# A change to a kernel

A Trainium2 kernel in raw Bass. Each change is traced through the code before it is run; then its result is given, and at the end why.

## The inputs

From the reference program:

~~~python
kernel_name = 'mk_dlrm_tower_d1_rec_r8_547c8e'
~~~

The reference program's inputs, by name, type and shape:

~~~text
r_bottom_output: float32 [512, 128]
ids: int32 [512, 26]
tbl_0: float32 [125000, 128]
tbl_1: float32 [1000, 128]
tbl_2: float32 [1000, 128]
tbl_3: float32 [12500, 128]
tbl_4: float32 [1000, 128]
tbl_5: float32 [12500, 128]
tbl_6: float32 [12500, 128]
tbl_7: float32 [12500, 128]
tbl_8: float32 [1250, 128]
tbl_9: float32 [12500, 128]
tbl_10: float32 [12500, 128]
tbl_11: float32 [12500, 128]
tbl_12: float32 [1250, 128]
tbl_13: float32 [1250, 128]
tbl_14: float32 [12500, 128]
tbl_15: float32 [1250, 128]
tbl_16: float32 [1000, 128]
tbl_17: float32 [1000, 128]
tbl_18: float32 [1000, 128]
tbl_19: float32 [1250, 128]
tbl_20: float32 [1000, 128]
tbl_21: float32 [1000, 128]
tbl_22: float32 [1250, 128]
tbl_23: float32 [1250, 128]
tbl_24: float32 [1000, 128]
tbl_25: float32 [1000, 128]
W_top1: float32 [479, 512]
b_top1: float32 [512]
W_top2: float32 [512, 256]
b_top2: float32 [256]
W_top3: float32 [256, 1]
~~~

## The kernel

This version passes the check below. Lines that stand in the diff are not repeated here, as marked.

~~~python
from contextlib import ExitStack
import concourse.bass as bass
from concourse import mybir
F32 = mybir.dt.float32
F32R = mybir.dt.float32r
I32 = mybir.dt.int32
ALU = mybir.AluOpType
ACT = mybir.ActivationFunctionType
B = 512
D = 128
TABLES = 26
NF = TABLES + 1
LANES = 128
TILES = B // LANES
Q = 4
QP = 32
FP = 28
U = LANES // Q
LOOKED_UP = [1, 2, 4, 8, 16, 17, 12, 18, 20, 13, 21, 24, 15, 25]
LONG = [8, 12, 13, 15]
NL = len(LOOKED_UP)
GATHERED = [i for i in range(TABLES) if i not in LOOKED_UP]
NG = len(GATHERED)
# ... lines 24 to 30 stand in the diff
MAX_KC = max(KCS)
MAX_HALF = MAX_KC // 2
SPREAD = 112
DELTAS = NF // 2
ZG = 9
ZC = NF // ZG
ZK = ZG * DELTAS
H1, H2 = 512, 256
M1, M2 = H1 // 128, H2 // 128
UNIT = 16
# ... lines 41 to 54 stand in the diff
    return KCS[1] if LOOKED_UP[j] in LONG else KCS[0]
def row_column(j, c):
# ... lines 57 to 64 stand in the diff
            order.append(("compare", j + 1, 0))
# ... lines 66 to 87 stand in the diff
    ctx = ExitStack()
    with ctx:
        def sb(name, shape, dt=F32):
# ... lines 91 to 99 stand in the diff
        bot = sb("bot", [128, B])
        rows = sb("rows", [128, TILES, NG, D])
        emb = sb("emb", [128, TILES, LANES, FP])
        z = sb("z", [128, NF * DELTAS])
        zt = sb("zt", [ZK, 2, ZC, LANES])
        h1 = sb("h1", [128, 2, M1, LANES])
        h2 = sb("h2", [128, 2, M2, LANES])
        y = sb("y", [1, B])
        raw = sb("raw", [KP, RAW_RING, MAX_KC * D])
        hi = sb("hi", [KP, HL_RING, MAX_KC * D], F32R)
        lo = sb("lo", [KP, HL_RING, MAX_KC * D], F32R)
        far = sb("far", [KP, 2, B])
        ids_b = sb("ids_b", [128, ID_RING, B], I32)
        onehot = sb("onehot", [KP, OH_RING, MAX_HALF, B], F32R)
        row_i = sb("row_i", [KP, sum(KCS)], I32)
        row_f = sb("row_f", [KP, sum(KCS)])
        scrap = sb("scrap", [KP, 1])
        neg_row = sb("neg_row", [KP, sum(KCS)])
        ident = sb("ident", [128, 128])
        idle = sb("idle", [128, IDLE])
        w1z = sb("w1z", [ZK, ZC, H1])
        w1b = sb("w1b", [128, H1])
        w2_sb = sb("w2_sb", [128, M1, H2])
        w3_sb = sb("w3_sb", [128, M2])
# ... lines 124 to 136 stand in the diff
        out_done = sem("out_done")
        ident_set = sem("ident_set")
        ones_set = sem("ones_set")
        row_set = sem("row_set")
# ... lines 141 to 149 stand in the diff
        oh_used = sem("oh_used")
        turned = sem("turned")
        emb_look = sem("emb_look")
        emb_bot = sem("emb_bot")
        emb_turned = sem("emb_turned")
        gram_done = sem("gram_done")
        cut_act = sem("cut_act")
        cut_dve = sem("cut_dve")
        pairs_ready = sem("pairs_ready")
        z_ready = sem("z_ready")
        pairs_done = sem("pairs_done")
        zt_ready = sem("zt_ready")
        l1_done = sem("l1_done")
        h1_act = sem("h1_act")
        h1_dve = sem("h1_dve")
        l2_done = sem("l2_done")
        h2_act = sem("h2_act")
        h2_dve = sem("h2_dve")
        l3_done = sem("l3_done")
        y_ready = sem("y_ready")
        block = ctx.enter_context(nc.Block())
        @block.sync
        def _(sp):
# ... lines 173 to 179 stand in the diff
                table = tables[LOOKED_UP[j]].rearrange("(p k) d -> p (k d)", k=chunks(j))
# ... lines 181 to 189 stand in the diff
                if j >= RAW_RING:
                    sp.wait_ge(lo_ready, 2 * (j - RAW_RING + 1))
                load_rows(j, 0, chunks(j), raw_in[j % RAW_RING])
                if j == NL // 2:
                    sp.dma_start(bot[:], bottom).then_inc(bot_in, 16)
            sp.dma_start(w1z[:], w1[0:ZC * ZK, :].rearrange("(c k) n -> k c n", c=ZC)).then_inc(w_in, 16)
            sp.dma_start(w1b[:], w1[ZC * ZK:, :]).then_inc(w_in, 16)
            sp.dma_start(w2_sb[:], w2.rearrange("(c k) n -> k c n", c=M1)).then_inc(w_in, 16)
            sp.dma_start(w3_sb[:], w3).then_inc(w_in, 16)
            sp.dma_start(b1_sb[:], b1).then_inc(w_in, 16)
            sp.dma_start(b2_sb[:], b2).then_inc(w_in, 16)
            for t in range(TILES):
                sp.wait_ge(y_ready, t + 1)
                sp.dma_start(out[t * LANES:(t + 1) * LANES, :].rearrange("b o -> o b"),
                             y[:, t * LANES:(t + 1) * LANES]).then_inc(out_done, 16)
            sp.wait_ge(out_done, 16 * TILES)
        @block.gpsimd
        def _(pool):
            for a, n in ((0, KCS[0]), (KCS[0], KCS[1])):
                nc.gpsimd.iota(row_i[:, a:a + n], pattern=[[1, n]], base=0, channel_multiplier=n).then_inc(row_set, 1)
            pool.wait_ge(ones_set, 1)
            nc.gpsimd.affine_select(out=ident[:], in_=ident[:], compare_op=ALU.is_equal, fill=0.0, base=0,
                                    pattern=[[-1, 128]], channel_multiplier=1).then_inc(ident_set, 1)
            pool.wait_ge(ids_in, 16)
            for t in range(TILES):
                for g, slots in enumerate(GROUPS):
                    for slot in slots:
                        n = NG * t + slot - 1
                        if n:
                            nc.gpsimd.memset(idle[:], 0.0).then_inc(apart, 1)
                            pool.wait_ge(apart, n)
                        table = GATHERED[slot - 1]
                        col = t * TABLES + table
                        nc.gpsimd.indirect_dma_start(
                            out=rows[:, t, slot - 1, :], out_offset=None, in_=tables[table],
                            in_offset=bass.IndirectOffsetOnAxis(ap=ids_sb[:, col:col + 1], axis=0),
                        ).then_inc(rows_in[t][g], 16)
        @block.scalar
        def _(act):
            def split(j, half=0):
                if j >= HL_RING:
                    act.wait_ge(oh_used, 2 * (j - HL_RING + 1))
                if j == 0:
                    each = chunks(0) // 2 * D
                    act.wait_ge(raw_in[0] if half else first_raw_in, 32)
                    part = slice(half * each, (half + 1) * each)
                    nc.scalar.copy(hi[:, 0, part], raw[:, 0, part]).then_inc(hi_ready, 1)
                    return
                act.wait_ge(raw_in[j % RAW_RING], 32 * (j // RAW_RING + 1))
                nc.scalar.copy(hi[:, j % HL_RING, 0:chunks(j) * D], raw[:, j % RAW_RING, 0:chunks(j) * D]
                               ).then_inc(hi_ready, 2)
            act.dma_start(ids_sb[:], ids).then_inc(ids_in, 16)
# ... lines 242 to 277 stand in the diff
                    if t == NL - 2:
                        act.wait_ge(bot_in, 16)
                        nc.scalar.copy(emb[:, :, :, 0].rearrange("d t (u q) -> d t q u", q=Q),
                                       bot[:].rearrange("d (t q u) -> d t q u", t=TILES, q=Q)).then_inc(emb_bot, 1)
                elif step == "turn":
                    act.wait_ge(turned, turn_count(t, part))
                    b = bank(step, t, part)
                    slots = GROUPS[part]
                    n = len(slots)
                    nc.scalar.copy(emb[:, t, :, slots[0]:slots[0] + n],
                                   ring[:, b, 0:n * LANES].rearrange("d (p f) -> d p f", f=n)
                                   ).then_inc(emb_turned, 1)
                elif step == "gram":
                    if part != STEPS // UNITS - 1:
                        continue
                    if t >= 2:
# ... lines 294 to 300 stand in the diff
                        act.wait_ge(l1_done, 2 * (t - 1))
                    act.wait_ge(pairs_done, t + 1)
                    b = bank(step, t)
                    nc.scalar.copy(zt[:, t % 2, :, :], ring[0:ZK, b, 0:ZC * LANES].rearrange("k (c p) -> k c p", c=ZC)
                                   ).then_inc(zt_ready, 1)
                elif step == "l1":
                    if t == 0:
                        act.wait_ge(w_in, 16 * 6)
                    if t >= 2:
# ... lines 310 to 320 stand in the diff
                        act.wait_ge(l3_done, t - 1)
                    if part == 1:
                        continue
                    b = bank(step, t, 0)
                    act.wait_ge(l2_done, M2 * t + 1)
                    nc.scalar.activation(h2[:, t % 2, 0, :], ring[:, b, 0:LANES], ACT.Relu,
                                         bias=b2_sb[:, 0:1]).then_inc(h2_act, 1)
                elif step == "l3":
                    b = bank(step, t)
                    act.wait_ge(l3_done, t + 1)
                    nc.scalar.copy(y[0:1, t * LANES:(t + 1) * LANES], ring[0:1, b, 0:LANES]).then_inc(y_ready, 1)
        @block.vector
        def _(dve):
            nc.vector.memset(ident[:], 1.0).then_inc(ones_set, 1)
# ... lines 335 to 370 stand in the diff
                    if t >= 2:
# ... lines 372 to 378 stand in the diff
                    if t:
                        dve.wait_ge(z_ready, t)
                    nc.vector.transpose(pairs[:, 0:NF - 1, :], gram[:, t % 2, 1:NF, :]).then_inc(pairs_ready, 1)
                    nc.vector.transpose(pairs[:, NF - 1:, :], gram[:, t % 2, 0:DELTAS, :]).then_inc(pairs_ready, 1)
                    dve.wait_ge(pairs_ready, 2 * (t + 1))
                    if t:
                        dve.wait_ge(pairs_done, t)
                    start = pairs[:, 0, 0:1]
                    picked = bass.AP(start.tensor, start.offset, [list(start.ap[0]), [QP + 1, NF], [QP, DELTAS]])
                    nc.vector.tensor_copy(z[:].rearrange("p (g e) -> p g e", g=NF), picked).then_inc(z_ready, 1)
                elif step == "l1":
                    if t == 0:
                        dve.wait_ge(w_in, 16 * 6)
                    if t >= 2:
# ... lines 393 to 402 stand in the diff
                        dve.wait_ge(l3_done, t - 1)
                    if part == 0:
                        continue
                    b = bank(step, t, 1)
                    dve.wait_ge(l2_done, M2 * t + 2)
                    nc.vector.tensor_scalar(h2[:, t % 2, 1, :], ring[:, b, 0:LANES],
                                            b2_sb[:, 1:2], 0.0, ALU.add, ALU.max).then_inc(h2_dve, 1)
# ... lines 410 to 450 stand in the diff
                        pe.wait_ge(hi_ready, n + 1)
                        for part_of in (hi, lo):
                            if part_of is lo:
# ... lines 454 to 464 stand in the diff
                        mm.then_inc(oh_used, 1)
                elif step == "turn":
                    wait_emptied(step, t, part)
                    slots = GROUPS[part]
                    pe.wait_ge(rows_in[t][part], 16 * len(slots))
                    turn = ring[:, b, 0:len(slots) * LANES].rearrange("d (p f) -> d p f", f=len(slots))
                    for n, slot in enumerate(slots):
                        mm = nc.tensor.transpose(turn[:, :, n], rows[:, t, slot - 1, :],
                                                 ident[:])
                    mm.then_inc(turned, 1)
                elif step == "gram":
                    unit, rest = divmod(part, STEPS // UNITS)
                    if part == 0:
                        if t == 0:
# ... lines 479 to 490 stand in the diff
                elif step == "pairs":
                    wait_emptied(step, t)
                    pe.wait_ge(z_ready, t + 1)
                    for c in range(ZC):
# ... lines 495 to 515 stand in the diff
                    wait_emptied(step, t, part)
                    for k in range(M1):
                        half, n = divmod(k, M1 // 2)
                        if part == 0:
                            pe.wait_ge(h1_act if half else h1_dve, M1 // 2 * t + n + 1)
                        mm = nc.tensor.matmul(ring[:, b, 0:LANES], w2_sb[:, k, part * 128:(part + 1) * 128],
                                              h1[:, t % 2, k, :], start=(k == 0), stop=(k == M1 - 1))
                    mm.then_inc(l2_done, 1)
                elif step == "l3":
                    wait_emptied(step, t)
                    for k in range(M2):
                        pe.wait_ge(h2_dve if k % 2 else h2_act, t + 1)
                        mm = nc.tensor.matmul(ring[0:1, b, 0:LANES], w3_sb[:, k:k + 1], h2[:, t % 2, k, :],
                                              start=(k == 0), stop=(k == M2 - 1))
                    mm.then_inc(l3_done, 1)
def pair_rows():
    rows = []
    for g in range(NF):
        for delta in range(1, DELTAS + 1):
            i, j = sorted((SLOTS[g], SLOTS[(g + delta) % NF]))
            rows.append(i * (2 * NF - i - 1) // 2 + j - i - 1)
    return rows
def kernel(**inputs):
    import numpy as np
    import concourse.bacc as bacc
    from concourse.bass_utils import run_bass_kernel_spmd
    nc = bacc.Bacc("TRN2", target_bir_lowering=False, num_devices=1)
    arrays = {}
    def given(name, array):
        array = np.ascontiguousarray(array)
        arrays[name] = array
        return nc.dram_tensor(name, array.shape, mybir.dt.from_np(array.dtype), kind="ExternalInput").ap()
    w1 = np.asarray(inputs["W_top1"])
    order = pair_rows() + list(range(NF * DELTAS, w1.shape[0]))
    ids = np.asarray(inputs["ids"]).reshape(TILES, Q, U, TABLES).transpose(0, 2, 1, 3).reshape(TILES, LANES, TABLES)
    bottom_d = given("bottom_t", np.asarray(inputs["r_bottom_output"]).T)
    ids_d = given("ids", ids.transpose(1, 0, 2).reshape(LANES, TILES * TABLES))
    ids_t_d = given("ids_t", ids.reshape(B, TABLES).T[LOOKED_UP])
    tables_d = [given(f"tbl_{i}", inputs[f"tbl_{i}"]) for i in range(TABLES)]
    w1_d = given("w1", w1[order])
    b1_d = given("b1", np.asarray(inputs["b_top1"]).reshape(M1, 128).T)
    w2_d = given("w2", inputs["W_top2"])
    b2_d = given("b2", np.asarray(inputs["b_top2"]).reshape(M2, 128).T)
    w3_d = given("w3", np.asarray(inputs["W_top3"]).reshape(M2, 128).T)
    out_d = nc.dram_tensor("out", (B, 1), F32, kind="ExternalOutput").ap()
    tower(nc, bottom_d, ids_d, ids_t_d, tables_d, w1_d, b1_d, w2_d, b2_d, w3_d, out_d)
    return run_bass_kernel_spmd(nc, [arrays], core_ids=[0]).results[0]["out"]
~~~

## The check

Each version is built for the chip and then run in the instruction-level simulator with its race detector on. The run must end, and the outputs must be finite and agree with the reference within bounds. A version can fail by a data race, a semaphore race, a deadlock, NaN or inf, wrong values, a read of memory that it has not written, or a refusal by the build. The simulator fills memory that was never written with NaN and refuses most reads of bytes that still belong to an earlier tile.

## Change 1, to the kernel above

~~~diff
--- before.py
+++ after.py
@@ -24,7 +24,7 @@
 SLOTS = [0] + [i + 1 for i in GATHERED + LOOKED_UP]
 IDLE = 32
 GROUP = 4
-GROUPS = [range(a, a + GROUP) for a in range(1, NG + 1, GROUP)]
+GROUPS = [range(a, min(a + GROUP, NG + 1)) for a in range(1, NG + 1, GROUP)]
 TURNS = len(GROUPS)
 KP = 125
 KCS = (8, 10)
@@ -41,14 +41,14 @@
 UNITS = U // UNIT
 STEPS = 4
 STEP = U // STEPS
-BANKS = 4
-WARM_UP = 4
-WARM_ON = 6
+BANKS = 2
+GPS = 3
+TOP = 3
+WARM_UP = 7
 OH_RING = 4
 HL_RING = 2
 RAW_RING = 3
-ID_RING = 3
-FROM_PSUM = 2
+ID_RING = 4
 def slot_of(j):
     return 1 + NG + j
 def chunks(j):
@@ -57,8 +57,7 @@
     return (KCS[0] if LOOKED_UP[j] in LONG else 0) + c
 def work_order():
     order = []
-    behind = {1: (0, 0), 3: (0, 1), 4: (0, 2), 5: (1, 0), 6: (1, 1), 7: (1, 2), 9: (2, 0), 10: (2, 1), 11: (2, 2),
-              13: (3, 0)}
+    behind = {1: (0, 0), 3: (0, 1), 4: (0, 2), 6: (1, 0), 7: (1, 1), 9: (1, 2), 10: (2, 0), 12: (2, 1)}
     order += [("compare", 0, 0)]
     for j in range(NL):
         if j + 1 < NL:
@@ -66,22 +65,23 @@
         order.append(("look", j, 0))
         if j in behind:
             order.append(("turn", *behind[j]))
-    order += [("gram", 0, 0), ("gram", 0, 1), ("gram", 0, 2), ("gram", 0, 3), ("turn", 3, 1),
-              ("gram", 1, 0), ("turn", 3, 2), ("gram", 1, 1), ("pairs", 0, 0),
-              ("l1", 0, 0), ("gram", 1, 2), ("l1", 0, 1), ("gram", 1, 3), ("l1", 0, 2), ("gram", 2, 0), ("l1", 0, 3),
-              ("gram", 2, 1), ("pairs", 1, 0), ("l2", 0, 0), ("gram", 2, 2), ("l2", 0, 1), ("gram", 2, 3),
-              ("l1", 1, 0), ("gram", 3, 0), ("l1", 1, 1), ("gram", 3, 1), ("l1", 1, 2), ("gram", 3, 2), ("l1", 1, 3),
-              ("pairs", 2, 0), ("gram", 3, 3), ("l3", 0, 0), ("l2", 1, 0), ("l2", 1, 1),
-              ("l1", 2, 0), ("l1", 2, 1), ("l1", 2, 2), ("l1", 2, 3), ("l3", 1, 0), ("pairs", 3, 0),
-              ("l2", 2, 0), ("l2", 2, 1), ("l1", 3, 0), ("l1", 3, 1), ("l1", 3, 2),
-              ("l1", 3, 3), ("l3", 2, 0), ("l2", 3, 0), ("l2", 3, 1), ("l3", 3, 0)]
+    order += [("gram", 0, 0), ("turn", 2, 2), ("turn", 3, 0), ("gram", 0, 1), ("bottom", 0, 0), ("turn", 3, 1),
+              ("gram", 0, 2), ("bottom", 0, 1), ("bottom", 1, 0), ("gram", 0, 3), ("turn", 3, 2), ("gram", 1, 0),
+              ("gram", 1, 1), ("pairs", 0, 0), ("l1", 0, 0), ("l1", 0, 1), ("gram", 1, 2), ("l1", 0, 2), ("l1", 0, 3),
+              ("gram", 1, 3), ("bottom", 1, 1), ("bottom", 2, 0), ("gram", 2, 0), ("l2", 0, 0), ("gram", 2, 1),
+              ("l2", 0, 1), ("pairs", 1, 0), ("gram", 2, 2), ("l1", 1, 0), ("l1", 1, 1), ("gram", 2, 3),
+              ("l1", 1, 2), ("l1", 1, 3), ("gram", 3, 0), ("bottom", 2, 1), ("bottom", 3, 0), ("gram", 3, 1),
+              ("l2", 1, 0), ("pairs", 2, 0), ("gram", 3, 2), ("l2", 1, 1), ("l3", 0, 0), ("gram", 3, 3),
+              ("l1", 2, 0), ("l1", 2, 1), ("l1", 2, 2), ("l1", 2, 3), ("bottom", 3, 1), ("l3", 1, 0),
+              ("l2", 2, 0), ("l2", 2, 1), ("pairs", 3, 0), ("l3", 2, 0), ("l1", 3, 0), ("l1", 3, 1),
+              ("l1", 3, 2), ("l1", 3, 3), ("l2", 3, 0), ("l2", 3, 1), ("l3", 3, 0)]
     return order
 ORDER = work_order()
-def use_of(step, i, part):
-    return step, i, part // 2 if step == "l1" else part
-USES = list(dict.fromkeys(use_of(*s) for s in ORDER if s[0] not in ("compare", "gram")))
+USES = [s for s in ORDER if s[0] in ("turn", "pairs", "l2", "l3")]
 def bank(step, i, part=0):
-    return USES.index(use_of(step, i, part)) % BANKS
+    return USES.index((step, i, part)) % BANKS
+def gram_bank(t, unit):
+    return (UNITS * t + unit) % GPS
 def turn_count(t, g):
     return TURNS * t + g + 1
 def tower(nc, bottom, ids, ids_t, tables, w1, b1, w2, b2, w3, out):
@@ -91,9 +91,6 @@
             return ctx.enter_context(nc.sbuf_tensor(name, shape, dt))
         def sem(name):
             return ctx.enter_context(nc.semaphore(name))
-        with (nc.sbuf_tensor("pick_row", [NL, NL, 128], F32R) as pick_row,
-              nc.sbuf_tensor("idt", [NL, B], F32R) as idt, nc.sbuf_tensor("idt_i", [NL, B], I32) as idt_i):
-            pass
         gram = sb("gram", [128, 2, NF, U])
         pairs = sb("pairs", [128, NF - 1 + DELTAS, QP])
         ids_sb = sb("ids_sb", [128, TILES * TABLES], I32)
@@ -124,13 +121,13 @@
         b1_sb = sb("b1_sb", [128, M1])
         b2_sb = sb("b2_sb", [128, M2])
         ring = ctx.enter_context(nc.psum_tensor("ring", [128, BANKS, 512], F32))
-        gps = ctx.enter_context(nc.psum_tensor("gps", [128, 2 * UNITS, 512], F32))
+        top = ctx.enter_context(nc.psum_tensor("top", [128, TOP, 512], F32))
+        gps = ctx.enter_context(nc.psum_tensor("gps", [128, GPS, 512], F32))
         ids_in = sem("ids_in")
         bot_in = sem("bot_in")
         w_in = sem("w_in")
         first_raw_in = sem("first_raw_in")
         raw_in = [sem(f"raw_in{k}") for k in range(RAW_RING)]
-        idt_in = sem("idt_in")
         idb_in = [sem(f"idb_in{k}") for k in range(ID_RING)]
         rows_in = [[sem(f"rows_in{t}_{g}") for g in range(TURNS)] for t in range(TILES)]
         apart = sem("apart")
@@ -141,9 +138,6 @@
         row_ready = sem("row_ready")
         hi_ready = sem("hi_ready")
         lo_ready = sem("lo_ready")
-        idt_ready = sem("idt_ready")
-        pick_ready = sem("pick_ready")
-        ids_spread = sem("ids_spread")
         far_ready = sem("far_ready")
         oh_dve = sem("oh_dve")
         oh_act = sem("oh_act")
@@ -173,7 +167,7 @@
             def load_ids(j):
                 if j >= ID_RING:
                     sp.wait_ge(oh_dve, 2 * (j - ID_RING + 1))
-                    sp.wait_ge(far_ready, 2 * (j - ID_RING + 1))
+                    sp.wait_ge(far_ready, j - ID_RING + 1)
                 sp.dma_start(ids_b[:, j % ID_RING, :],
                              ids_t[j:j + 1, :].broadcast_to([128, B])).then_inc(idb_in[j % ID_RING], 16)
             def load_rows(j, c0, c1, landed):
@@ -181,9 +175,8 @@
                 for p0, p1 in ((0, SPREAD), (SPREAD, KP)):
                     sp.dma_start(raw[p0:p1, j % RAW_RING, c0 * D:c1 * D],
                                  table[p0:p1, c0 * D:c1 * D]).then_inc(landed, 16)
-            sp.dma_start(idt_i[:], ids_t).then_inc(idt_in, 16)
+            load_ids(0)
             load_rows(0, 0, chunks(0) // 2, first_raw_in)
-            load_ids(0)
             load_rows(0, chunks(0) // 2, chunks(0), raw_in[0])
             for j in range(1, NL):
                 load_ids(j)
@@ -242,36 +235,28 @@
             act.wait_ge(row_ready, 2)
             nc.scalar.activation(scrap[:], neg_row[:, 0:1], ACT.Abs)
             for step, t, part in ORDER:
-                if step == "compare" and t == 0:
-                    for half in range(2):
-                        c = row_column(0, half * chunks(0) // 2)
-                        split(0, half)
-                        if half == 0:
-                            act.wait_ge(idb_in[0], 16)
-                        nc.scalar.activation(far[:, half, :], ids_b[0:KP, 0, :], ACT.Abs,
-                                             bias=neg_row[:, c:c + 1]).then_inc(far_ready, 1)
-                        act.wait_ge(far_ready, half + 1)
-                        nc.scalar.activation(onehot[:, half, 0, :], far[:, half, :], ACT.Relu,
-                                             bias=1.0, scale=-1.0).then_inc(oh_act, 1)
-                elif step == "compare":
+                if step == "compare":
                     act.wait_ge(idb_in[t % ID_RING], 16 * (t // ID_RING + 1))
-                    for half in range(2):
-                        c = row_column(t, half * chunks(t) // 2)
-                        act.wait_ge(oh_act, 2 * t)
-                        nc.scalar.activation(far[:, half, :], ids_b[0:KP, t % ID_RING, :], ACT.Abs,
-                                             bias=neg_row[:, c:c + 1]).then_inc(far_ready, 1)
-                    if t < HL_RING:
+                    if t >= 2:
+                        act.wait_ge(oh_act, t - 1)
+                    c = row_column(t, 0)
+                    nc.scalar.activation(far[:, t % 2, :], ids_b[0:KP, t % ID_RING, :], ACT.Abs,
+                                         bias=neg_row[:, c:c + 1]).then_inc(far_ready, 1)
+                    if 0 < t < HL_RING:
                         split(t)
-                    act.wait_ge(far_ready, 2 * t + 2)
+                    act.wait_ge(far_ready, t + 1)
                     n = 2 * t
-                    if n + 1 >= OH_RING:
-                        act.wait_ge(oh_used, n + 1 - OH_RING + 1)
-                    nc.scalar.activation(onehot[:, n % OH_RING:n % OH_RING + 2, 0, :], far[:], ACT.Relu,
-                                         bias=1.0, scale=-1.0).then_inc(oh_act, 2)
+                    if n >= OH_RING:
+                        act.wait_ge(oh_used, n - OH_RING + 1)
+                    nc.scalar.activation(onehot[:, n % OH_RING, 0, :], far[:, t % 2, :], ACT.Relu,
+                                         bias=1.0, scale=-1.0).then_inc(oh_act, 1)
+                    if t == 0:
+                        split(0, 0)
+                        split(0, 1)
                 elif step == "look":
                     act.wait_ge(oh_used, 2 * (t + 1))
                     nc.scalar.copy(emb[:, :, :, slot_of(t)],
-                                   ring[:, bank(step, t), :].rearrange("d (t p) -> d t p", t=TILES)
+                                   gps[:, t % GPS, :].rearrange("d (t p) -> d t p", t=TILES)
                                    ).then_inc(emb_look, 1)
                     if t + HL_RING < NL:
                         split(t + HL_RING)
@@ -294,7 +279,7 @@
                         act.wait_ge(pairs_ready, 2 * (t - 1))
                     act.wait_ge(gram_done, t * UNITS + 1)
                     nc.scalar.copy(gram[:, t % 2, :, 0:UNIT].rearrange("p g u -> p u g"),
-                                   gps[:, t % 2 * UNITS, 0:UNIT * NF].rearrange("p (u g) -> p u g", g=NF)
+                                   gps[:, gram_bank(t, 0), 0:UNIT * NF].rearrange("p (u g) -> p u g", g=NF)
                                    ).then_inc(cut_act, 1)
                 elif step == "pairs":
                     if t >= 2:
@@ -310,11 +295,10 @@
                         act.wait_ge(l2_done, M2 * (t - 1))
                     if part != M1 - 1:
                         continue
-                    b = bank(step, t, part)
                     act.wait_ge(l1_done, 2 * t + 2)
                     for n in range(M1 // 2):
                         m = M1 // 2 + n
-                        nc.scalar.activation(h1[:, t % 2, m, :], ring[:, b, n * LANES:(n + 1) * LANES], ACT.Relu,
+                        nc.scalar.activation(h1[:, t % 2, m, :], top[:, (2 * t + 1) % TOP, n * LANES:(n + 1) * LANES], ACT.Relu,
                                              bias=b1_sb[:, m:m + 1]).then_inc(h1_act, 1)
                 elif step == "l2":
                     if t >= 2:
@@ -335,36 +319,31 @@
             dve.wait_ge(row_set, 2)
             nc.vector.tensor_copy(row_f[:], row_i[:]).then_inc(row_ready, 1)
             nc.vector.tensor_scalar(neg_row[:], row_i[:], -1.0, None, ALU.mult).then_inc(row_ready, 1)
-            dve.wait_ge(ident_set, 1)
-            nc.vector.tensor_copy(pick_row[:], ident[0:NL, 0:NL].unsqueeze(2).broadcast_to([NL, NL, 128])
-                                  ).then_inc(pick_ready, 1)
-            dve.wait_ge(idt_in, 16)
-            nc.vector.tensor_copy(idt[:], idt_i[:]).then_inc(idt_ready, 1)
             dve.wait_ge(row_ready, 2)
+            def rest(t, start, end, halves):
+                dve.wait_ge(hi_ready, 2 if end == chunks(t) * D and t == 0 else 2 * t + halves)
+                if t >= HL_RING:
+                    dve.wait_ge(oh_used, 2 * (t - HL_RING + 1))
+                nc.vector.tensor_tensor(lo[:, t % HL_RING, start:end], raw[:, t % RAW_RING, start:end],
+                                        hi[:, t % HL_RING, start:end].bitcast(F32),
+                                        ALU.subtract).then_inc(lo_ready, halves)
             for step, t, part in ORDER:
                 if step == "compare":
-                    dve.wait_ge(ids_spread, t + 1)
+                    dve.wait_ge(idb_in[t % ID_RING], 16 * (t // ID_RING + 1))
                     for half in range(2):
                         n = 2 * t + half
                         if n >= OH_RING:
                             dve.wait_ge(oh_used, n - OH_RING + 1)
-                        for k in range(1, chunks(t) // 2):
+                        for k in range(1 - half, chunks(t) // 2):
                             c = row_column(t, half * chunks(t) // 2 + k)
-                            if half == 0 and k == FROM_PSUM + 1:
-                                dve.wait_ge(idb_in[t % ID_RING], 16 * (t // ID_RING + 1))
-                            of = gps[0:KP, t % 4, :] if k <= FROM_PSUM else ids_b[0:KP, t % ID_RING, :]
-                            ins = nc.vector.tensor_scalar(onehot[:, n % OH_RING, k, :], of,
+                            ins = nc.vector.tensor_scalar(onehot[:, n % OH_RING, k, :], ids_b[0:KP, t % ID_RING, :],
                                                           row_f[:, c:c + 1], None, ALU.is_equal)
                         ins.then_inc(oh_dve, 1)
-                        if half == 0 or t == 0:
-                            end = chunks(t) * D
-                            start, end = (half * end // 2, (half + 1) * end // 2) if t == 0 else (0, end)
-                            dve.wait_ge(hi_ready, 2 * t + (half + 1 if t == 0 else 2))
-                            if t >= HL_RING:
-                                dve.wait_ge(oh_used, 2 * (t - HL_RING + 1))
-                            nc.vector.tensor_tensor(lo[:, t % HL_RING, start:end], raw[:, t % RAW_RING, start:end],
-                                                    hi[:, t % HL_RING, start:end].bitcast(F32),
-                                                    ALU.subtract).then_inc(lo_ready, 1 if t == 0 else 2)
+                        if half == 0 and t > 0:
+                            rest(t, 0, chunks(t) * D, 2)
+                    if t == 0:
+                        rest(0, 0, chunks(0) // 2 * D, 1)
+                        rest(0, chunks(0) // 2 * D, chunks(0) * D, 1)
                 elif step == "gram":
                     if part != STEPS - 1:
                         continue
@@ -372,7 +351,7 @@
                         dve.wait_ge(pairs_ready, 2 * (t - 1))
                     dve.wait_ge(gram_done, t * UNITS + 2)
                     nc.vector.tensor_copy(gram[:, t % 2, :, UNIT:2 * UNIT].rearrange("p g u -> p u g"),
-                                          gps[:, t % 2 * UNITS + 1, 0:UNIT * NF].rearrange("p (u g) -> p u g", g=NF)
+                                          gps[:, gram_bank(t, 1), 0:UNIT * NF].rearrange("p (u g) -> p u g", g=NF)
                                           ).then_inc(cut_dve, 1)
                     dve.wait_ge(cut_dve, t + 1)
                     dve.wait_ge(cut_act, t + 1)
@@ -393,10 +372,9 @@
                         dve.wait_ge(l2_done, M2 * (t - 1))
                     if part != M1 // 2 - 1:
                         continue
-                    b = bank(step, t, part)
                     dve.wait_ge(l1_done, 2 * t + 1)
                     for m in range(M1 // 2):
-                        nc.vector.tensor_scalar(h1[:, t % 2, m, :], ring[:, b, m * LANES:(m + 1) * LANES],
+                        nc.vector.tensor_scalar(h1[:, t % 2, m, :], top[:, 2 * t % TOP, m * LANES:(m + 1) * LANES],
                                                 b1_sb[:, m:m + 1], 0.0, ALU.add, ALU.max).then_inc(h1_dve, 1)
                 elif step == "l2":
                     if t >= 2:
@@ -410,41 +388,28 @@
         @block.tensor
         def _(pe):
             def wait_emptied(step, t, part=0):
-                n = USES.index(use_of(step, t, part))
+                n = USES.index((step, t, part))
                 if n < BANKS:
                     return
                 was, i, g = USES[n - BANKS]
-                if was == "look":
-                    pe.wait_ge(emb_look, i + 1)
-                elif was == "turn":
+                if was == "turn":
                     pe.wait_ge(emb_turned, turn_count(i, g))
                 elif was == "pairs":
                     pe.wait_ge(zt_ready, i + 1)
-                elif was == "l1":
-                    pe.wait_ge(h1_act if g else h1_dve, M1 // 2 * (i + 1))
                 elif was == "l2":
                     pe.wait_ge(h2_dve if g else h2_act, i + 1)
                 elif was == "l3":
                     pe.wait_ge(y_ready, i + 1)
             pe.wait_ge(ident_set, 1)
-            def warm(count):
-                for n in range(count):
-                    nc.tensor.matmul(gps[:, 2 * UNITS - 1, 0:LANES], ident[:], ident[:], start=True, stop=True)
-            warm(WARM_UP)
+            for n in range(WARM_UP):
+                nc.tensor.matmul(gps[:, GPS - 1, 0:LANES], ident[:], ident[:], start=True, stop=True)
             for step, t, part in ORDER:
-                b = bank(step, t, part) if step not in ("gram", "compare") else None
+                b = bank(step, t, part) if step in ("turn", "pairs", "l2", "l3") else None
                 if step == "compare":
-                    if t == 0:
-                        pe.wait_ge(pick_ready, 1)
-                        pe.wait_ge(idt_ready, 1)
-                    if t >= 4:
-                        pe.wait_ge(oh_dve, 2 * (t - 3))
-                    nc.tensor.matmul(gps[:, t % 4, :], pick_row[:, t, :], idt[:], start=True, stop=True
-                                     ).then_inc(ids_spread, 1)
-                    if t == 1:
-                        warm(WARM_ON)
+                    continue
                 elif step == "look":
-                    wait_emptied(step, t)
+                    if t >= GPS:
+                        pe.wait_ge(emb_look, t - GPS + 1)
                     for half in range(2):
                         n = 2 * t + half
                         pe.wait_ge(oh_dve, n + 1)
@@ -454,11 +419,11 @@
                                 pe.wait_ge(lo_ready, n + 1)
                             each = chunks(t) // 2
                             for i in range(each):
-                                k = (i + 1) % each
+                                k = i if half else (i + 1) % each
                                 c = each * half + k
-                                if part_of is hi and k == 0:
-                                    pe.wait_ge(oh_act, n + 1)
-                                mm = nc.tensor.matmul(ring[:, b, :], part_of[:, t % HL_RING, c * D:(c + 1) * D],
+                                if part_of is hi and c == 0:
+                                    pe.wait_ge(oh_act, t + 1)
+                                mm = nc.tensor.matmul(gps[:, t % GPS, :], part_of[:, t % HL_RING, c * D:(c + 1) * D],
                                                       onehot[:, n % OH_RING, k, :],
                                                       start=(half == 0 and i == 0 and part_of is hi),
                                                       stop=(half == 1 and i == each - 1 and part_of is lo))
@@ -479,12 +444,14 @@
                             pe.wait_ge(emb_bot, 1)
                             pe.wait_ge(emb_look, NL)
                         pe.wait_ge(emb_turned, turn_count(t, TURNS - 1))
-                    if t >= 2 and rest == 0:
-                        pe.wait_ge(cut_dve if unit else cut_act, t - 1)
+                    n = UNITS * t + unit
+                    if n >= GPS and rest == 0:
+                        i, half = divmod(n - GPS, UNITS)
+                        pe.wait_ge(cut_dve if half else cut_act, i + 1)
                     for k in range(rest * STEP, (rest + 1) * STEP):
                         for q in range(Q):
                             one = emb[:, t, Q * (UNIT * unit + k) + q, 0:NF]
-                            mm = nc.tensor.matmul(gps[QP * q:QP * q + NF, t % 2 * UNITS + unit, k * NF:(k + 1) * NF],
+                            mm = nc.tensor.matmul(gps[QP * q:QP * q + NF, gram_bank(t, unit), k * NF:(k + 1) * NF],
                                                   one, one, start=True, stop=True)
                     if rest == STEPS // UNITS - 1:
                         mm.then_inc(gram_done, 1)
@@ -495,21 +462,25 @@
                         mm = nc.tensor.transpose(ring[0:ZK, b, c * LANES:(c + 1) * LANES],
                                                  z[:, c * ZK:(c + 1) * ZK], ident[:])
                     mm.then_inc(pairs_done, 1)
+                elif step == "bottom":
+                    if t == 0 and part == 0:
+                        pe.wait_ge(w_in, 16 * 6)
+                    n = 2 * t + part
+                    if n >= TOP:
+                        i, half = divmod(n - TOP, 2)
+                        pe.wait_ge(h1_act if half else h1_dve, M1 // 2 * (i + 1))
+                    for m in range(M1 // 2):
+                        c = M1 // 2 * part + m
+                        nc.tensor.matmul(top[:, n % TOP, m * LANES:(m + 1) * LANES], w1b[:, c * 128:(c + 1) * 128],
+                                         bot[:, t * LANES:(t + 1) * LANES], start=(m == 0), stop=False)
                 elif step == "l1":
-                    if t == 0:
-                        pe.wait_ge(w_in, 16 * 6)
-                    blocks = range(part, part + 2) if part % 2 == 0 else ()
-                    if part % 2 == 0:
-                        wait_emptied(step, t, part)
-                    for m in blocks:
-                        nc.tensor.matmul(ring[:, b, m % 2 * LANES:(m % 2 + 1) * LANES], w1b[:, m * 128:(m + 1) * 128],
-                                         bot[:, t * LANES:(t + 1) * LANES], start=(m == part), stop=False)
+                    half, m = divmod(part, M1 // 2)
                     if part == 0:
                         pe.wait_ge(zt_ready, t + 1)
                     for c in range(ZC):
-                        mm = nc.tensor.matmul(ring[:, b, part % 2 * LANES:(part % 2 + 1) * LANES],
+                        mm = nc.tensor.matmul(top[:, (2 * t + half) % TOP, m * LANES:(m + 1) * LANES],
                                               w1z[:, c, part * 128:(part + 1) * 128], zt[:, t % 2, c, :],
-                                              start=False, stop=(part % 2 == 1 and c == ZC - 1))
+                                              start=False, stop=(m == M1 // 2 - 1 and c == ZC - 1))
                     if part % 2:
                         mm.then_inc(l1_done, 1)
                 elif step == "l2":
~~~

### Trace

1. Hunks in order.
- `GROUPS` gains `min(a + GROUP, NG + 1)`.
- `BANKS` goes from 4 to 2; new `GPS = 3`, `TOP = 3`; `WARM_UP = 7`; `ID_RING = 4`.
- `behind` and the tail of `ORDER` are rewritten, with a new step "bottom". `USES` keeps only turn, pairs, l2 and l3; `gram_bank` is new.
- `pick_row`, `idt`, `idt_i` and four semaphores are removed. PSUM is now `ring` 2, `top` 3 and `gps` 3 banks.
- SP: the `far_ready` wait is rescaled, and `load_ids(0)` moves first.
- ACT: one Abs and one Relu per compare; look and gram read `gps`; l1 reads `top`.
- DVE: compare reads `ids_b` only, a new helper `rest` is added, and gram and l1 are re-indexed.
- PE: the compare matmul is removed, look goes to `gps`, the gram wait changes, "bottom" and l1 write `top`.

2. Shapes and space. NG = 26 − 14 = 12, so the groups start at 1, 5, 9 and `min` changes nothing; TURNS = 3. PSUM holds 2 + 3 + 3 = 8 banks, which fits. `ids_b` grows by 512·4 = 2 KiB per partition. Lines 91 to 99 show too little to form the SBUF total, so no sum is made.

3. Name `rest`. In the DVE body it is a function; in the PE body `unit, rest = divmod(...)` is a local of another function. The two do not clash.

4. `onehot` coverage. ACT writes slot 2t%4, k = 0 (column c = 0). DVE writes half 0 for k = 1..each−1 and half 1 for k = 0..each−1. PE reads k = (i+1)%each in half 0 and k = i in half 1, so every (slot, k) read has a writer. `c == 0` occurs only at half 0, k = 0, and waits `oh_act >= t+1`. DVE's `tensor_scalar` on int32 `ids_b` with an fp32 pointer scalar `row_f` is an SBUF operand converted on read; the Trainium skill's page "VectorE: DVE Perf Modes" states integers convert to fp32, exact below 2^24, and ids here are below 1250.

5. Reuse in the compare phase.
- `far[:, t%2]`: Abs t overwrites what Relu t−2 read. Relu t−2 brings `oh_act` to t−1, and that is the wait.
- ACT's `onehot` slot 2t%4 was last read by half n−4, whose end gives `oh_used` = n−3 = n − OH_RING + 1. DVE uses the same formula per half.
- `ids_b` slot j%4: SP waits `oh_dve >= 2(j−3)` and `far_ready >= j−3`, both readers of table j−4. Can these waits deadlock? Compare j−4 needs look j−6 and earlier and, through `hi_ready`, the rows of table j−4 itself; all these rows were issued before, so no cycle forms.

6. `hi_ready` and `lo_ready`. ACT's order is compare 0 (split(0,0) → 1, split(0,1) → 2), compare 1 (split(1) → 4), look 0 (split(2) → 6). `rest(0,0,half,1)` waits 1; the second has `end == chunks(0)*D`, so it waits 2; t = 1 waits 4, t = 13 waits 28. `lo_ready` runs 1, 2, 4, …, 2t+2. PE's waits n+1 and SP's `2*(j−2)` lie within those values, and each is reached only by the intended `rest`. DVE's `rest(t)` waits `oh_used >= 2(t−1)`, look t−2, which precedes compare t in `ORDER`.

7. Look into `gps[t%3]`. Look t ≥ 3 waits `emb_look >= t−2`, ACT's copy of look t−3. Look 2 follows the warm-up matmuls in bank 2 on the same engine with `start=True`. ACT's copy waits `oh_used >= 2(t+1)`, the last matmul. Gram (0,0) waits `emb_look >= 14`, so all three banks are free before the first gram write.

8. Gram banks. n = 0..7 map to banks 0,1,2,0,1,2,0,1. n = 3 (t 1, unit 1) waits `cut_act >= 1`, the reader of n = 0. n = 4 waits `cut_dve >= 1`; n = 5 `cut_act >= 2`; n = 7 gives divmod(4,2) = (2,0), `cut_act >= 3`. ACT's copy for tile t sits at (gram,t,1) and DVE's at (gram,t,3); each comes before the PE step that waits on it, for example (gram,0,3) before (gram,2,0). ACT's (gram,2,1) waits `pairs_ready >= 2`, given by DVE at (gram,0,3). No cycle.

9. Turns. Their order is (0,0),(0,1),(0,2),(1,0),(1,1),(1,2),(2,0),(2,1),(2,2),(3,0),(3,1),(3,2), ascending, so `turn_count` matches `turned` and `emb_turned`. Every (gram,t,0) follows (turn,t,2).

10. The two-bank `ring`. After 12 turns `USES` runs pairs0, l2(0,0), l2(0,1), pairs1, l2(1,0), pairs2, l2(1,1), l3 0, l3 1, l2(2,0), l2(2,1), pairs3, l3 2, l2(3,0), l2(3,1), l3 3. Each waits on the reader of the use two earlier: l3 1 waits `h2_dve >= 2`, l2(2,0) waits `y_ready >= 1`, l3 3 waits `h2_act >= 4`. The counts of each semaphore rise in tile order, and each reader stands at an earlier place in `ORDER`. The removed look and l1 branches are no longer reachable.

11. `top`. Bottom n writes bank n%3, and n ≥ 3 waits the h1 reader of n−3.
- n = 3 (1,1), bank 0: `h1_dve >= 2`, from DVE's (l1,0,1), earlier in order.
- n = 4, bank 1: `h1_act >= 2`, from (l1,0,3).
- n = 5, bank 2: `h1_dve >= 4`, from (l1,1,1), before (bottom,2,1).
- n = 7, bank 1: `h1_dve >= 6`, from (l1,2,1); it comes after (l1,2,3) and before (l1,3,2).
Every l1 half follows its bottom. Does a second `start=True` hit an open bank? The Trainium skill's page "PSUM — Partial Sum Buffer" states that `first_mm` clears the written-bits of the whole bank, and a later matmul overwrites where they are clear. m = 0 clears and writes columns 0:128, m = 1 overwrites 128:256, and l1 then adds. The next start on that bank waits for the reader. While DVE reads bank 2t%3, PE writes (2t+1)%3, a different bank.

12. `bot` and weights. Does "bottom" read `bot` after its DMA? PE waited `emb_bot >= 1` at (gram,0,0), and ACT's copy had waited `bot_in >= 16`; `w_in >= 96` is waited at (bottom,0,0), ahead of all `w1z`, `w2_sb` and `w3_sb` reads. The weight DMAs follow `load_rows(13)`, which needs only `lo_ready >= 22`.

13. Double buffers. `h1[t%2]` waits `l2_done >= 2(t−1)`; l2(0,1) precedes (l1,2,1), and l2(1,1) precedes (l1,3,1). `zt` at pairs2 waits `l1_done >= 2`, at pairs3 `>= 4`, both earlier. `h2` at t = 2 waits `l3_done >= 1`, and l3 0 precedes l2(2,0); t = 3 waits 2, from l3 1. DVE's (gram,3,3) waits `pairs_done >= 3`, and pairs2 precedes it. DVE's (gram,2,3) waits pairs1, also earlier.

14. Removed waits. `ids_spread`, `pick_ready`, `idt_ready` and DVE's `ident_set` wait guarded only removed buffers. DVE's `memset(ident)` stays ordered through `ones_set`. The removed aliasing block leaves `gram` and `pairs` with no earlier tenant.

15. No fault was found. The riskiest new access is the reuse of `top` bank 0 by (bottom,1,1) while DVE may still read it, closed by `pe.wait_ge(h1_act if half else h1_dve, M1 // 2 * (i + 1))`. The forecast is a pass.

Verdict before the run: it passes the check (chance of passing: 85 in 100).

### Result

The version passed the check. It also gave the right result on a Trainium2 chip.

## Why change 1 passed

A near version failed with a data race:

~~~text
PsumBankConflict: PSUM bank conflict (core 0): PE WRITE(top) and the earlier DVE READ(top) both use PSUM bank 2, partitions 0-31, and nothing orders them: the earlier instruction is DVE instruction #130 and engine PE is only synchronized with DVE instructions through #128.
Prior Instruction I-838 : DVE TensorScalarPtr out=[dt.float32@h1_set+128:[[1024, 128], [1, 128]]] in=[dt.float32@top_set+128:[[1024, 128], [1, 128]], dt.float32@b1_sb_set+1:[[4, 128], [1, 1]], 0] op0=AluOpType.add reverse0=False op1=AluOpType.max reverse1=False apply_transpose=False is_tensor_scalar_addr=False is_scalar_tensor_tensor=False is_tensor_tensor_scan=False negate_second_output=False  update:S[h1_dve]++1
[cut]
~~~

From that version to this one (the hunks that bear on the fault; 9 others are left out):

~~~diff
--- before.py
+++ after.py
@@ -43,4 +43,6 @@
 STEP = U // STEPS
 BANKS = 2
+GPS = 3
+TOP = 3
 WARM_UP = 7
 OH_RING = 4
@@ -117,6 +122,6 @@
         b2_sb = sb("b2_sb", [128, M2])
         ring = ctx.enter_context(nc.psum_tensor("ring", [128, BANKS, 512], F32))
-        top = ctx.enter_context(nc.psum_tensor("top", [128, 2, 512], F32))
-        gps = ctx.enter_context(nc.psum_tensor("gps", [128, 2 * UNITS, 512], F32))
+        top = ctx.enter_context(nc.psum_tensor("top", [128, TOP, 512], F32))
+        gps = ctx.enter_context(nc.psum_tensor("gps", [128, GPS, 512], F32))
         ids_in = sem("ids_in")
         bot_in = sem("bot_in")
@@ -294,5 +299,5 @@
                     for n in range(M1 // 2):
                         m = M1 // 2 + n
-                        nc.scalar.activation(h1[:, t % 2, m, :], top[:, t % 2, m * LANES:(m + 1) * LANES], ACT.Relu,
+                        nc.scalar.activation(h1[:, t % 2, m, :], top[:, (2 * t + 1) % TOP, n * LANES:(n + 1) * LANES], ACT.Relu,
                                              bias=b1_sb[:, m:m + 1]).then_inc(h1_act, 1)
                 elif step == "l2":
@@ -370,5 +375,5 @@
                     dve.wait_ge(l1_done, 2 * t + 1)
                     for m in range(M1 // 2):
-                        nc.vector.tensor_scalar(h1[:, t % 2, m, :], top[:, t % 2, m * LANES:(m + 1) * LANES],
+                        nc.vector.tensor_scalar(h1[:, t % 2, m, :], top[:, 2 * t % TOP, m * LANES:(m + 1) * LANES],
                                                 b1_sb[:, m:m + 1], 0.0, ALU.add, ALU.max).then_inc(h1_dve, 1)
                 elif step == "l2":
@@ -457,20 +464,22 @@
                     mm.then_inc(pairs_done, 1)
                 elif step == "bottom":
-                    if t == 0:
+                    if t == 0 and part == 0:
                         pe.wait_ge(w_in, 16 * 6)
-                    if t >= 2:
-                        pe.wait_ge(h1_dve, M1 // 2 * (t - 1))
-                        pe.wait_ge(h1_act, M1 // 2 * (t - 1))
-                    for m in range(M1):
-                        nc.tensor.matmul(top[:, t % 2, m * LANES:(m + 1) * LANES], w1b[:, m * 128:(m + 1) * 128],
+                    n = 2 * t + part
+                    if n >= TOP:
+                        i, half = divmod(n - TOP, 2)
+                        pe.wait_ge(h1_act if half else h1_dve, M1 // 2 * (i + 1))
+                    for m in range(M1 // 2):
+                        c = M1 // 2 * part + m
+                        nc.tensor.matmul(top[:, n % TOP, m * LANES:(m + 1) * LANES], w1b[:, c * 128:(c + 1) * 128],
                                          bot[:, t * LANES:(t + 1) * LANES], start=(m == 0), stop=False)
                 elif step == "l1":
+                    half, m = divmod(part, M1 // 2)
                     if part == 0:
                         pe.wait_ge(zt_ready, t + 1)
                     for c in range(ZC):
-                        mm = nc.tensor.matmul(top[:, t % 2, part * LANES:(part + 1) * LANES],
+                        mm = nc.tensor.matmul(top[:, (2 * t + half) % TOP, m * LANES:(m + 1) * LANES],
                                               w1z[:, c, part * 128:(part + 1) * 128], zt[:, t % 2, c, :],
-                                              start=False, stop=(part % 2 == 1 and c == ZC - 1),
-                                              skip_group_check=(part >= M1 // 2))
+                                              start=False, stop=(m == M1 // 2 - 1 and c == ZC - 1))
                     if part % 2:
                         mm.then_inc(l1_done, 1)
~~~

The weak point is the first layer's accumulator `top`. The rule stands in the Trainium skill's page "PSUM — Partial Sum Buffer": two engines on one bank × quadrant collide even at disjoint columns. The message applies the same rule.

In the near version all four blocks of tile t share `top[:, t % 2, ...]`. DVE starts after `dve.wait_ge(l1_done, 2 * t + 1)` and reads columns 0:256, while PE goes on with l1 parts 2 and 3 into columns 256:512 of that bank with no wait on `h1_dve`. I-838 reads `top_set+128` with `b1_sb_set+1`, which is m = 1 of tile 0. Bank 2 is likely the first bank of `top`, after the two of `ring`. The PE write is cut from the message and is likely ("l1", 0, 2).

This version writes `top[:, (2 * t + half) % TOP, ...]`. DVE reads bank `2 * t % TOP` while PE fills `(2 * t + 1) % TOP`. A bank is reopened only after `pe.wait_ge(h1_act if half else h1_dve, M1 // 2 * (i + 1))`. The original kernel had the same DVE wait, protected by `part // 2 if step == "l1"`, which gave each half its own `ring` bank. The run on the chip also gave the right result.

The trace in hindsight. The forecast was right. Step 11 decided it with "While DVE reads bank 2t%3, PE writes (2t+1)%3"; step 15 ranked bank reuse above that split.

Step 2 is false in "show too little to form the SBUF total": every shape is printed, and they add to 211,224 bytes per partition against about 208 KiB, a margin of about 1,500 bytes. The build accepted it.

Step 14 is false in "guarded only removed buffers": `ids_spread` guarded the read of `gps[0:KP, t % 4, :]`, and DVE's `ident_set` wait guarded its read of `ident`; both tensors stay, and only those reads went.

Guesses: "ids here are below 1250" in step 4 rests on unprinted inputs, and "no earlier tenant" in step 14 on allocator behaviour.

To carry over. When a change repacks matmul outputs into PSUM banks, check for each ScalarE or VectorE read which bank TensorE may still be writing at that moment; disjoint columns of one bank × quadrant do not separate them. Where all SBUF shapes are printed, add them up even for a 2 KiB growth.
